# Runtime-conditional edge gathers for the trailing chunk octets in both layers, with a new arrival handshake on the Pool queue

A Trainium2 kernel in raw Bass, reviewed for correctness before it was run.

## The reference

~~~python
import numpy as np
import jax
import jax.numpy as jnp
def _softmax(x, axis=-1):
    return jax.nn.softmax(x, axis=axis)
def _gelu(x):
    return jax.nn.gelu(x, approximate=True)
def _silu(x):
    return jax.nn.silu(x)
def _sigmoid(x):
    return jax.nn.sigmoid(x)
def _layernorm(x, axis=-1, eps=1e-05):
    m = jnp.mean(x, axis=axis, keepdims=True)
    v = jnp.var(x, axis=axis, keepdims=True)
    return (x - m) / jnp.sqrt(v + eps)
def _scatter_add(tgt, idx, src, axis=0):
    return tgt.at[idx].add(src)
def _segment_sum(src, seg, n):
    return jax.ops.segment_sum(src, seg, n)
kernel_name = 'mk_gnn_preln_d2_gnn_r8_1e8d78'
def setup_inputs(seed: int=0):
    np.random.seed(seed)
    _w = jnp.asarray
    def _rec_inputs():
        import jax
        import jax.numpy as jnp
        _gk = jax.random.key(seed)
        x = -0.0001126 + 1 * jax.random.normal(jax.random.fold_in(_gk, 1), (3750, 256), jnp.float32)
        src = jax.random.randint(jax.random.fold_in(_gk, 2), (120000,), 0, 3750, jnp.int32)
        dst = jnp.minimum((3750 * jax.random.uniform(jax.random.fold_in(_gk, 3), (120000,)) ** 2.0).astype(jnp.int32), 29999)
        _o = jnp.argsort(dst, stable=True)
        src = src[_o]
        dst = dst[_o]
        edge_type_8 = jax.random.randint(jax.random.fold_in(_gk, 12), (120000,), 0, 8, jnp.int32)
        return (x, src, dst, edge_type_8)
    x, src, dst, edge_type_8 = _rec_inputs()
    def _L0_gnn_setup():
        import jax, jax.numpy as jnp
        import numpy as np
        N_NODES = 3750
        N_EDGES = 60000
        IN_FEAT = 256
        OUT_FEAT = 256
        N_RELS = 8
        N_HEADS = 4
        HEAD_DIM = OUT_FEAT // N_HEADS
        LEAKY_SLOPE = 0.2
        key = jax.random.key(seed)
        ks = jax.random.split(key, 8)
        inputs = jax.random.normal(ks[0], (N_NODES, IN_FEAT), dtype=jnp.float32)
        conv_weights = jax.random.normal(ks[1], (N_RELS, N_HEADS, IN_FEAT, HEAD_DIM), dtype=jnp.float32) * (1.0 / np.sqrt(IN_FEAT))
        attn_l = jax.random.normal(ks[2], (N_RELS, N_HEADS, HEAD_DIM), dtype=jnp.float32) * 0.1
        attn_r = jax.random.normal(ks[3], (N_RELS, N_HEADS, HEAD_DIM), dtype=jnp.float32) * 0.1
        h_bias = jax.random.normal(ks[4], (OUT_FEAT,), dtype=jnp.float32) * 0.02
        edge_src = jax.random.randint(ks[5], (N_EDGES,), 0, N_NODES, dtype=jnp.int32)
        edge_dst = jax.random.randint(ks[6], (N_EDGES,), 0, N_NODES, dtype=jnp.int32)
        edge_type = jax.random.randint(ks[7], (N_EDGES,), 0, N_RELS, dtype=jnp.int32)
        return {'inputs': inputs, 'conv_weights': conv_weights, 'attn_l': attn_l, 'attn_r': attn_r, 'h_bias': h_bias, 'edge_src': edge_src, 'edge_dst': edge_dst, 'edge_type': edge_type}
    _L0_gnn_all = _L0_gnn_setup()
    _L0_gnn_in = {k: v for k, v in _L0_gnn_all.items() if k in ('conv_weights', 'attn_l', 'attn_r', 'h_bias')}
    del _L0_gnn_all
    def _L1_gnn_setup():
        import jax, jax.numpy as jnp
        import numpy as np
        N_NODES = 2500
        N_EDGES = 80000
        D = 256
        N_RELS = 8
        N_BASES = 4
        LN_EPS = 1e-05
        key = jax.random.key(seed)
        ks = jax.random.split(key, 8)
        node_feats = jax.random.normal(ks[0], (N_NODES, D), dtype=jnp.float32)
        src = jax.random.randint(ks[1], (N_EDGES,), 0, N_NODES, dtype=jnp.int32)
        dst = jax.random.randint(ks[2], (N_EDGES,), 0, N_NODES, dtype=jnp.int32)
        edge_types = jax.random.randint(ks[3], (N_EDGES,), 0, N_RELS, dtype=jnp.int32)
        basis = jax.random.normal(ks[4], (N_BASES, D, D), dtype=jnp.float32) * (1.0 / np.sqrt(D))
        comp = jax.random.normal(ks[5], (N_RELS, N_BASES), dtype=jnp.float32) * (1.0 / np.sqrt(N_BASES))
        loop_w = jax.random.normal(ks[6], (D, D), dtype=jnp.float32) * (1.0 / np.sqrt(D))
        h_bias = jnp.zeros((D,), dtype=jnp.float32)
        ln_gamma = jnp.ones((D,), dtype=jnp.float32)
        ln_beta = jnp.zeros((D,), dtype=jnp.float32)
        return {'node_feats': node_feats, 'src': src, 'dst': dst, 'edge_types': edge_types, 'basis': basis, 'comp': comp, 'loop_w': loop_w, 'h_bias': h_bias, 'ln_gamma': ln_gamma, 'ln_beta': ln_beta}
    _L1_gnn_all = _L1_gnn_setup()
    _L1_gnn_in = {k: v for k, v in _L1_gnn_all.items() if k in ('basis', 'comp', 'loop_w', 'h_bias', 'ln_gamma', 'ln_beta')}
    del _L1_gnn_all
    return {'x': x, 'src': src, 'dst': dst, 'edge_type_8': edge_type_8, 'L0_gnn_conv_weights': _L0_gnn_in['conv_weights'], 'L0_gnn_attn_l': _L0_gnn_in['attn_l'], 'L0_gnn_attn_r': _L0_gnn_in['attn_r'], 'L0_gnn_h_bias': _L0_gnn_in['h_bias'], 'L1_gnn_basis': _L1_gnn_in['basis'], 'L1_gnn_comp': _L1_gnn_in['comp'], 'L1_gnn_loop_w': _L1_gnn_in['loop_w'], 'L1_gnn_h_bias': _L1_gnn_in['h_bias'], 'L1_gnn_ln_gamma': _L1_gnn_in['ln_gamma'], 'L1_gnn_ln_beta': _L1_gnn_in['ln_beta']}
def reference(x, src, dst, edge_type_8, L0_gnn_conv_weights, L0_gnn_attn_l, L0_gnn_attn_r, L0_gnn_h_bias, L1_gnn_basis, L1_gnn_comp, L1_gnn_loop_w, L1_gnn_h_bias, L1_gnn_ln_gamma, L1_gnn_ln_beta):
    import jax
    import jax.numpy as jnp
    def _L0_gnn_ref(inputs, conv_weights, attn_l, attn_r, h_bias, edge_src, edge_dst, edge_type):
        import jax, jax.numpy as jnp
        import numpy as np
        N_NODES = 3750
        N_EDGES = 60000
        IN_FEAT = 256
        OUT_FEAT = 256
        N_RELS = 8
        N_HEADS = 4
        HEAD_DIM = OUT_FEAT // N_HEADS
        LEAKY_SLOPE = 0.2
        feat_all = jnp.einsum('ni,rhid->rnhd', inputs, conv_weights)
        feat_src_e = feat_all[edge_type, edge_src]
        feat_dst_e = feat_all[edge_type, edge_dst]
        el = jnp.sum(feat_src_e * attn_l[edge_type], axis=-1)
        er = jnp.sum(feat_dst_e * attn_r[edge_type], axis=-1)
        e = jax.nn.leaky_relu(el + er, negative_slope=LEAKY_SLOPE)
        m = jax.ops.segment_max(e, edge_dst, num_segments=N_NODES)
        ex = jnp.exp(e - m[edge_dst])
        denom = jax.ops.segment_sum(ex, edge_dst, num_segments=N_NODES)
        alpha = ex / denom[edge_dst]
        h = jax.ops.segment_sum(alpha[..., None] * feat_src_e, edge_dst, num_segments=N_NODES)
        h = h.reshape(N_NODES, OUT_FEAT) + h_bias
        return h
    def _L1_gnn_ref(node_feats, src, dst, edge_types, basis, comp, loop_w, h_bias, ln_gamma, ln_beta):
        import jax, jax.numpy as jnp
        import numpy as np
        N_NODES = 2500
        N_EDGES = 80000
        D = 256
        N_RELS = 8
        N_BASES = 4
        LN_EPS = 1e-05
        W = jnp.einsum('rb,bio->rio', comp, basis)
        h_all = jnp.einsum('ni,rio->nro', node_feats, W)
        msgs = h_all[src, edge_types]
        agg = jax.ops.segment_sum(msgs, dst, num_segments=node_feats.shape[0])
        rgcn_out = agg + node_feats @ loop_w + h_bias
        h = jax.nn.gelu(rgcn_out + node_feats, approximate=False)
        mu = jnp.mean(h, axis=-1, keepdims=True)
        var = jnp.mean(jnp.square(h - mu), axis=-1, keepdims=True)
        return (h - mu) * jax.lax.rsqrt(var + LN_EPS) * ln_gamma + ln_beta
    h = jnp.maximum(_layernorm(x, axis=-1), 0.0)
    x = x + _L0_gnn_ref(h, L0_gnn_conv_weights, L0_gnn_attn_l, L0_gnn_attn_r, L0_gnn_h_bias, src, dst, edge_type_8)
    h = jnp.maximum(_layernorm(x, axis=-1), 0.0)
    x = x + _L1_gnn_ref(h, src, dst, edge_type_8, L1_gnn_basis, L1_gnn_comp, L1_gnn_loop_w, L1_gnn_h_bias, L1_gnn_ln_gamma, L1_gnn_ln_beta)
    return x
_drawn_inputs = setup_inputs
def setup_inputs(seed=0):
    import zlib
    import numpy as np
    out = dict(_drawn_inputs(seed))
    spreads = {'L1_gnn_h_bias': (0.0, 0.455), 'L1_gnn_ln_gamma': (1.0, 0.2), 'L1_gnn_ln_beta': (0.0, 0.1)}
    factors = {'L0_gnn_h_bias': 2.68}
    for name, (base, spread) in spreads.items():
        noise = np.random.default_rng([zlib.crc32(name.encode()), seed]).standard_normal(out[name].shape)
        drawn = base * np.exp(spread * noise) if base else spread * noise
        out[name] = jnp.asarray(drawn.astype(out[name].dtype))
    for name, factor in factors.items():
        out[name] = (out[name] * factor).astype(out[name].dtype)
    return out
~~~

## The kernel before

This version passed the check below.

Parts that the change does not touch are left out, as marked.

~~~python
from contextlib import ExitStack
import concourse.bass as bass
import numpy as np
from concourse import mybir
N, E, D, NREL, NH, HD = 3750, 120000, 256, 8, 4, 64
NB = 30
TAIL = N - (NB - 1) * 128
PAIRS = (E + NB * 255) // 256
CH = 2 * PAIRS
G = 32
GROUPS = [(k, min(G, CH - k)) for k in range(0, CH, G)]
KT = -(-CH // 128)
ER, EC = 125, 960
EP = E + 128
ROW0 = D + NH
FAR = 1048576.0
NEG = -1e30
CUT = 1e31
BIG = float(2.0**100)
F32, I32, BF16, FR = mybir.dt.float32, mybir.dt.int32, mybir.dt.bfloat16, mybir.dt.float32r
UPPER = -4096
ALU = mybir.AluOpType
ACT = mybir.ActivationFunctionType
AX = mybir.AxisListType.X
VE, TE = mybir.EngineType.DVE, mybir.EngineType.PE
class Queue:
    def __init__(self, sem, lag=0):
        self.items, self.sem, self.n, self.lag = [], sem, 0, lag
    def __call__(self, fn, *waits):
        if self.lag and self.n >= self.lag:
            waits = (*waits, (self.sem, self.n + 1 - self.lag))
        self.n += 1
        self.items.append((fn, waits, (self.sem, 1)))
        return (self.sem, self.n)
    def quiet(self, fn, *waits):
        self.items.append((fn, waits, None))
    def dma(self, stream, fn, *waits):
        stream[1] += 16
        self.items.append((fn, waits, (stream[0], 16)))
        return (stream[0], stream[1])
    def last(self):
        return (self.sem, self.n)
    def play(self, eng):
        seen = {}
        for fn, waits, inc in self.items:
            for w in waits:
                if w is not None and seen.get(w[0].num, 0) < w[1]:
                    eng.wait_ge(w[0], w[1])
                    seen[w[0].num] = w[1]
            ins = fn(eng)
            if inc is not None:
                ins.then_inc(inc[0], inc[1])
def program(nc, x, src, dst, et, w0, al, ar, hb0, basis, comp, loopw, hb1, gam, bet, out):
    tab0 = nc.dram_tensor("tab0", [NB * 128 * NREL, ROW0], F32).ap()
    tab1 = nc.dram_tensor("tab1", [NB * 128 * NREL, D], F32).ap()
    w1d = nc.dram_tensor("w1d", [128, 18 * 256], F32).ap()
    sdst = nc.dram_tensor("sdst", [EP, 1], F32).ap()
    skey = nc.dram_tensor("skey", [EP, 1], F32).ap()
    okey = nc.dram_tensor("okey", [E], F32).ap()
    place = nc.dram_tensor("place", [N, 1], F32).ap()
    dlt = nc.dram_tensor("dlt", [KT * 128, 128], BF16).ap()
    qd = nc.dram_tensor("qd", [KT * 128, 127], F32).ap()
    lastd = nc.dram_tensor("lastd", [1 + KT * 128], F32).ap()
    contd = nc.dram_tensor("contd", [KT * 128 + 1], F32).ap()
    maskd = nc.dram_tensor("maskd", [6, KT * 128], F32).ap()
    rtot = nc.dram_tensor("rtot", [ER], F32).ap()
    ctx = ExitStack()
    with ctx:
        def sb(name, shape, dt=F32):
            return ctx.enter_context(nc.sbuf_tensor(name, shape, dt))
        def sem(name):
            return ctx.enter_context(nc.semaphore(name))
        def stream(name):
            return [sem(name), 0]
        def over(name, shape, dt, at):
            return nc.alloc_sbuf_tensor_at(name, shape, dt, offset=at)[tuple(slice(None) for _ in shape)]
        X = sb("X", [128, NB, D])
        acc_at = nc.sbuf_base
        ACC = sb("ACC", [128, NB * ROW0])
        z_at = nc.sbuf_base
        Z = sb("Z", [128, 2 * G * ROW0])
        FE = Z[:, :].rearrange("p (s k f) -> p s k f", s=2, f=ROW0)
        ST = Z[:, 0:2 * NREL * ROW0].rearrange("p (s r f) -> p s r f", s=2, f=ROW0)
        z0 = 2 * NREL * ROW0
        W0 = Z[:, z0:z0 + 4096].rearrange("p (c n) -> p c n", c=2)
        BAS = Z[:, z0 + 4096:z0 + 6144].rearrange("p (c b o) -> p c b o", c=2, b=4)
        PRD = Z[:, z0 + 6144:z0 + 8192]
        OHZ = sb("OHZ", [128, 2 * G * 128])
        OH = OHZ[:, :].rearrange("p (s k d) -> p s k d", s=2, d=128)
        W1 = OHZ[:, 0:4608].rearrange("p (c n) -> p c n", c=2)
        ERB = ACC[:, 6656:6656 + NB * 32]
        DLB = OHZ[:, G * 128:].bitcast(BF16).rearrange("p (s k e) -> p s k e", s=2, e=128)
        ALR = (OHZ[:, 4800:6848], Z[:, z0 + 4096:z0 + 6144])
        DN, SN, TN, KN, JN = (OHZ[0:ER, EC * i:EC * (i + 1)] for i in range(5))
        TK = OHZ[:, 4800:5824].rearrange("p (t e) -> p t e", e=128)
        TL = OHZ[:, 5824:6848].rearrange("p (t e) -> p t e", e=128)
        H = OHZ[:, 6848:7360].rearrange("p (s f) -> p s f", s=2)
        HT = OHZ[:, 7360:7872].rearrange("p (s f) -> p s f", s=2)
        ER3 = sb("ER3", [128, 3, NB * 32], BF16)
        idb = sb("idb", [128, 128], BF16)
        DL = sb("DL", [128, KT * 128], BF16)
        KI = sb("KI", [128, KT * 128], I32)
        TD = sb("TD", [128, KT, 128])
# ... lines 104 to 111 left out
        WH = (over("wh0", [128, 2, 2048], FR, acc_at), over("wh1", [128, 2, 2304], FR, z_at + 4 * z0))
        WX = (over("wx0", [128, 2, 2048], FR, z_at + 4 * z0 + 32768), over("wx1", [128, 2, 2304], FR, z_at + 4 * z0 + 18432))
        HX = (over("hx0", [128, 2, 2, 256], FR, acc_at + 16384), over("hx1", [128, 2, 2, 256], FR, z_at + 4 * z0 + 36864))
        HM = [t[:, a:a + 512].rearrange("p (s f) -> p s f", s=2) for t, a in ((ACC, 5120), (OHZ, 5632))]
        MT = (ACC[:, 5632:7680], OHZ[:, 4608:5632])
# ... lines 117 to 129 left out
        nbf = sb("nbf", [128, NB])
        nbi = sb("nbi", [128, NB], I32)
        nch = sb("nch", [128, NB])
        inc = sb("inc", [128, NB])
        zer = sb("zer", [128, NB])
        bse = sb("bse", [128, NB])
# ... lines 136 to 138 left out
        off = sb("off", [128, KT])
        offi = sb("offi", [128, KT], I32)
        bkc = sb("bkc", [128, KT])
        bkt = sb("bkt", [KT, 128])
        b260 = sb("b260", [KT, 32], I32)
        b32 = sb("b32", [KT, 64], I32)
        ki7 = sb("ki7", [128, G], I32)
        TH = sb("TH", [128, G, NREL])
        ERM = sb("ERM", [128, G, 32])
        TLB = ERM[:, 0:16, :].rearrange("p k r -> p (k r)").bitcast(BF16).rearrange("p (t e) -> p t e", e=128)
        ERS = sb("ERS", [128, G * 4])
        EV = sb("EV", [128, G * 4])
        E2 = sb("E2", [128, G * 4])
        QQ = sb("QQ", [128, 129])
        FW = sb("FW", [128, 128])
        BW = sb("BW", [128, 128])
        MX = sb("MX", [128, 128])
        ZR = sb("ZR", [128, 128])
        EX = sb("EX", [128, 128])
        PK = sb("PK", [128, 2])
        RV = sb("RV", [1, 2, 128])
        MK = sb("MK", [1, 6, 128])
        MA = sb("MA", [128, 6, KT])
        MB = sb("MB", [128, 4, KT])
        MC = sb("MC", [128, 2, KT])
        sf = sb("sf", [1, 128])
        tb = sb("tb", [1, 128])
        CF = sb("CF", [1, 2, 128])
        CC = sb("CC", [128, 2])
        g4 = sb("g4", [1, 8, 4])
        sp4 = sb("sp4", [1, 4])
        F4 = sb("F4", [128, 4])
        nxi = sb("nxi", [ER, 1], I32)
        nxt = sb("nxt", [ER, 1])
        vio = sb("vio", [1, 1])
        flag = sb("flag", [1, 1], I32)
        qi = TH[0:ER, :, :].rearrange("p k r -> p (k r)").bitcast(I32).rearrange("p (a q) -> p a q", a=2)
        qf_ = ERM[0:ER, 0:16, :].rearrange("p k r -> p (k r)").rearrange("p (a q) -> p a q", a=4)
        qc = sb("qc", [ER, 8])
        qn = sb("qn", [ER, 2], I32)
        qs = FW[0:ER, 0:60].rearrange("p (a n) -> p a n", a=2)
        PB = [ctx.enter_context(nc.psum_tensor(f"PB{i}", [128, 512], F32)) for i in range(8)]
        V, S, P = (Queue(sem(f"s_{n}"), lag=2) for n in ("dve", "act", "pool"))
        T, Y = (Queue(sem(f"s_{n}")) for n in ("pe", "sp"))
        d_e, d_w, d_m = (stream(f"d_{n}") for n in ("edges", "weights", "misc"))
        d_a, d_b = stream("d_attn"), stream("d_basis")
        d_x = [stream(f"d_x{i}") for i in range(4)]
        d_key, d_dst, d_off, d_w1 = (stream(f"d_{n}") for n in ("key", "dst", "off", "w1"))
        d_dlt, d_mk, d_qd = stream("d_dlt"), stream("d_mk"), stream("d_qd")
        d_wj = [stream(f"d_wj{j}") for j in range(5)]
        d_m1, d_m2, d_m3, d_m4 = (stream(f"d_m{i}") for i in range(4))
        d_gm, d_gq = stream("d_gm"), stream("d_gq")
        d_dlb = [stream("d_dlb0"), stream("d_dlb1")]
        d_tab = [stream("d_tab0"), stream("d_tab1")]
        d_fe = [[stream(f"d_fe{i}{j}") for j in range(4)] for i in range(2)]
        d_out = stream("d_out")
        def v(fn, *w):
            return V(fn, V.last(), *w)
        zx = V(lambda e: e.memset(X[:, NB - 1, :], 0.0))
        zn = V(lambda e: e.memset(nxi[:, :], 1 << 20))
        full = (NB - 1) * 128
        got_x = {}
        def load_x(i, a, b):
            t = Y.dma(d_x[i], lambda e: e.dma_start(X[:, a:b, :], x[a * 128:b * 128, :].rearrange("(b p) f -> p b f", p=128)))
            got_x.update({k: t for k in range(a, b)})
        load_x(0, 0, 6)
        Y.dma(d_e, lambda e: e.dma_start(DN.bitcast(I32), dst.rearrange("(p c) -> p c", c=EC)))
        Y.dma(d_e, lambda e: e.dma_start(SN.bitcast(I32), src.rearrange("(p c) -> p c", c=EC)))
        Y.dma(d_e, lambda e: e.dma_start(nxi[0:ER - 1, :], dst[EC:E].rearrange("(p c) -> p c", c=EC)[:, 0:1]), zn)
        got_e = Y.dma(d_e, lambda e: e.dma_start(TN.bitcast(I32), et.rearrange("(p c) -> p c", c=EC)))
        load_x(1, 6, 14)
        load_x(2, 14, NB - 1)
# ... lines 211 to 238 left out
        def chunk_masks():
            i = MA[:, 0, :].bitcast(I32)
            v(lambda e: e.tensor_copy(i, kid[:, :]), consts)
            v(lambda e: e.tensor_scalar(i, i, G - 1, None, ALU.bitwise_and))
            v(lambda e: e.tensor_copy(MA[:, 1, :], i))
            v(lambda e: e.tensor_scalar(MC[:, 0, :], MA[:, 1, :], 0.0, None, ALU.is_gt))
            v(lambda e: e.tensor_scalar(MA[:, 1, :], MA[:, 1, :], G - 1.0, None, ALU.is_lt))
            v(lambda e: e.tensor_scalar(MA[:, 2, :], kid[:, :], CH - 1.0, None, ALU.not_equal))
            v(lambda e: e.tensor_tensor(MC[:, 1, :], MA[:, 1, :], MA[:, 2, :], ALU.mult))
        def norm_scale(a, b):
# ... lines 249 to 251 left out
            return v(lambda e: e.scalar_tensor_tensor(nmr[:, a:b], mv[:, a:b, 0], -1.0, rs[:, a:b], ALU.mult, ALU.mult))
        def split(raw, hi, rest, tmp, *waits):
            m = V(lambda e: e.tensor_scalar(tmp.bitcast(I32), raw.bitcast(I32), UPPER, None, ALU.bitwise_and), V.last(), *waits)
            a = S(lambda e: e.activation(hi, tmp, ACT.Copy), m)
            return a, v(lambda e: e.tensor_tensor(rest, raw, tmp, ALU.subtract))
# ... lines 257 to 302 left out
        def sort_if_needed(e):
# ... lines 304 to 322 left out
            def piece(i, second):
                link, done = chain(q_c[second], i * (28 if second else 26))
                e.dma_start(di, dst[bass.ds(i * ER, ER)].rearrange("(p o) -> p o", o=1)).then_inc(q_l[second], 16)
                e.dma_start(dr, dst[bass.ds(i * ER, ER)].rearrange("(o q) -> o q", o=1).to_broadcast([ER, ER]))\
                    .then_inc(q_l[second], 16)
                if second:
                    e.dma_start(key, okey[bass.ds(i * ER, ER)].rearrange("(p o) -> p o", o=1)).then_inc(q_l[second], 16)
                hold(q_l[second], (i + 1) * (48 if second else 32))
                e.indirect_dma_start(cnt, None, place, bass.IndirectOffsetOnAxis(ap=di, axis=0)).then_inc(q_g[second], 16)
                link(e.tensor_copy(dcf, di))
                link(e.tensor_copy(drf[:, 0:ER], dr))
# ... lines 334 to 346 left out
                if second:
                    link(e.tensor_tensor(pos, cnt, rank, ALU.add))
                    link(e.tensor_copy(qn[:, 1:2], pos))
                    at = bass.IndirectOffsetOnAxis(ap=qn[:, 1:2], axis=0)
                    e.indirect_dma_start(sdst, at, dcf, None).then_inc(q_p[second], 16)
                    e.indirect_dma_start(skey, at, key, None).then_inc(q_p[second], 16)
                    hold(q_p[second], (i + 1) * 32)
                hold(q_s[second], (i + 1) * 16)
                assert done[0] == (28 if second else 26), done
            with e.If(e.value_load(flag[0:1, 0:1], min_val=0, max_val=E) > 0):
                link, done = chain(q_a[0], 0)
                link(e.memset(drf, -1.0))
# ... lines 359 to 364 left out
                e.wait_ge(q_0, 16)
                with e.Fori(0, E // ER) as i:
                    piece(i, 0)
                e.dma_start(qs[:, 0, :], nodes).then_inc(q_0, 16)
# ... lines 369 to 385 left out
                e.wait_ge(q_0, 80)
                with e.Fori(0, E // ER) as i:
                    piece(i, 1)
        state = {}
        def edge_steps():
            k = V(lambda e: e.scalar_tensor_tensor(KN, SN.bitcast(I32), 8.0, TN.bitcast(I32), ALU.mult, ALU.add), got_e)
            f = V(lambda e: e.tensor_copy(JN, DN.bitcast(I32)), got_e)
            Y.dma(d_key, lambda e: e.dma_start(skey[0:E, 0].rearrange("(p c) -> p c", c=EC), KN), k)
            Y.dma(d_key, lambda e: e.dma_start(okey.rearrange("(p c) -> p c", c=EC), KN), k)
            Y.dma(d_dst, lambda e: e.dma_start(sdst[0:E, 0].rearrange("(p c) -> p c", c=EC), JN), f)
            yield
            pad = V(lambda e: e.memset(SN[0:1, 0:128], 0.0), k)
            pad2 = V(lambda e: e.memset(SN[0:1, 128:256], FAR), k)
            stored_k = Y.dma(d_key, lambda e: e.dma_start(skey[E:EP, 0].rearrange("(p c) -> p c", p=1), SN[0:1, 0:128]), pad)
            stored_d = Y.dma(d_dst, lambda e: e.dma_start(sdst[E:EP, 0].rearrange("(p c) -> p c", p=1), SN[0:1, 128:256]), pad2)
            state["minus"] = V(lambda e: e.memset(MK[0:1, 0, 0:1], -1.0))
            chunk_masks()
            V(lambda e: e.tensor_copy(stt[:, 0:1], zer[:, 0:1]), consts)
            for b in range(1, NB):
                v(lambda e, b=b: e.tensor_scalar(TN, JN, 128.0 * b, 0.0, ALU.is_lt, ALU.add,
                                                 accum_out=cnp[0:ER, b:b + 1]), f)
                if b % 2 == 0:
                    yield
            v(lambda e: e.tensor_copy(nxt[:, :], nxi[:, :]))
            v(lambda e: e.scalar_tensor_tensor(TN[:, 0:EC - 1], JN[:, 0:EC - 1], 0.0, JN[:, 1:EC], ALU.add, ALU.is_gt,
                                               accum_out=cnp[0:ER, 30:31]))
            v(lambda e: e.tensor_tensor(cnp[0:ER, 31:32], JN[:, EC - 1:EC], nxt[:, :], ALU.is_gt))
            m = T(lambda e: e.matmul(PB[5][:, 256:288], ones[0:ER, :], cnp[0:ER, 0:32], start=True, stop=True),
                  V.last(), consts, state["free5"])
            V(lambda e: e.tensor_copy(stt[:, 0:NB], PB[5][:, 256:256 + NB]), m)
            v(lambda e: e.memset(stt[:, NB:NB + 1], float(E)))
            V(lambda e: e.tensor_reduce(vio[:, :], PB[5][0:1, 286:288], AX, ALU.add), m)
            state["flag"] = v(lambda e: e.tensor_copy(flag[:, :], vio[:, :]))
            state["free5"] = V.last()
            v(lambda e: e.scalar_tensor_tensor(nbf[:, :], stt[:, 1:NB + 1], 255.0, stt[:, 0:NB], ALU.add, ALU.subtract))
            v(lambda e: e.tensor_copy(nbi[:, :], nbf[:, :]))
            v(lambda e: e.tensor_scalar(nbi[:, :], nbi[:, :], 8, 1, ALU.arith_shift_right, ALU.logical_shift_left))
            v(lambda e: e.tensor_copy(nch[:, :], nbi[:, :]))
            v(lambda e: e.tensor_tensor_scan(inc[:, :], nch[:, :], zer[:, :], 0.0, ALU.add, ALU.add))
            v(lambda e: e.tensor_tensor(bse[:, :], inc[:, :], nch[:, :], ALU.subtract))
            v(lambda e: e.scalar_tensor_tensor(bse[:, :], bse[:, :], -128.0, stt[:, 0:NB], ALU.mult, ALU.add))
            yield
            kb = kid[:, :].unsqueeze(2).to_broadcast([128, KT, NB])
            def over(t):
                return t[:, :].unsqueeze(1).to_broadcast([128, KT, NB])
            v(lambda e: e.tensor_tensor(t830[:, :, :], over(inc), kb, ALU.is_le))
            v(lambda e: e.tensor_reduce(bk[:, :], t830[:, :, :], AX, ALU.add))
            v(lambda e: e.tensor_tensor(t830[:, :, :], over(io30),
                                        bk[:, :].unsqueeze(2).to_broadcast([128, KT, NB]), ALU.is_equal))
            v(lambda e: e.tensor_tensor(t830[:, :, :], t830[:, :, :], over(bse), ALU.mult))
            v(lambda e: e.tensor_reduce(off[:, :], t830[:, :, :], AX, ALU.add))
            v(lambda e: e.scalar_tensor_tensor(off[:, :], kid[:, :], 128.0, off[:, :], ALU.mult, ALU.add))
            v(lambda e: e.tensor_scalar(off[:, :], off[:, :], float(E), None, ALU.min))
            o = v(lambda e: e.tensor_copy(offi[:, :], off[:, :]))
            v(lambda e: e.tensor_scalar(lo[:, :], bk[:, :], 128.0, None, ALU.mult))
            b_ = v(lambda e: e.tensor_scalar(bkc[:, :], bk[:, :], float(NB - 1), None, ALU.min))
            m = T(lambda e: e.transpose(PB[5][0:KT, 256:384], bkc[:, :], ident[:, :]), b_, consts, state["free5"])
            V(lambda e: e.tensor_copy(bkt[:, :], PB[5][0:KT, 256:384]), m)
            v(lambda e: e.tensor_scalar(b32[:, :], bkt[:, 0:128:2], float(ROW0), None, ALU.mult))
            v(lambda e: e.tensor_scalar(b260[:, :], b32[:, 1:64:2], 16, None, ALU.logical_shift_left))
            v(lambda e: e.tensor_tensor(b260[:, :], b260[:, :], b32[:, 0:64:2], ALU.bitwise_or))
            state["blocks"] = v(lambda e: e.tensor_scalar(b32[:, :], bkt[:, 0:128:2], 32.0, None, ALU.mult))
            state["free5"] = V.last()
            yield
            P.quiet(sort_if_needed, state["flag"], stored_d, stored_k)
            for t in range(KT):
                at = bass.IndirectOffsetOnAxis(ap=offi[:, t:t + 1], axis=0)
                P.dma(d_off, lambda e, t=t, at=at: e.indirect_dma_start(TD[:, t, :], None, sdst, at), o, stored_d)
                got = P.dma(d_off, lambda e, t=t, at=at: e.indirect_dma_start(TK[:, t, :], None, skey, at), o, stored_k)
            for _ in range(4):
                yield
            loc = V(lambda e: e.tensor_tensor(TL[:, :, :], TD[:, :, :],
                                              lo[:, :].unsqueeze(2).to_broadcast([128, KT, 128]), ALU.subtract), got)
            cl = v(lambda e: e.tensor_copy(TLB[:, :, :], TL[:, :, :]))
            state["dlt"] = Y.dma(d_dlt, lambda e: e.dma_start(dlt.rearrange("(t p) e -> p t e", p=128), TLB[:, :, :]), cl)
            state["td"], state["tk"] = got, None
            for t in range(KT):
                m1 = T(lambda e, t=t: e.transpose(PB[5][:, 256:384], TL[:, t, :], ident[:, :]), loc, state["free5"])
                m2 = T(lambda e, t=t: e.transpose(PB[5][:, 384:512], TK[:, t, :], ident[:, :]), got, state["free5"])
                V(lambda e, t=t: e.tensor_copy(DL[:, 128 * t:128 * t + 128], PB[5][:, 256:384]), m1, m2)
                state["free5"] = V(lambda e, t=t: e.tensor_copy(KI[:, 128 * t:128 * t + 128], PB[5][:, 384:512]), m2)
                yield
            state["edges"] = state["tk"] = V.last()
        def by_chunk(t):
            return t.rearrange("(t p) -> p t", p=128)
        def mask_steps():
            df, dl, dp, cn = (MB[:, i, :] for i in range(4))
            ga, gb, mf, mb, co, gr = (MA[:, i, :] for i in range(6))
            v(lambda e: e.tensor_copy(df, TD[:, :, 0]), state["td"])
            o = v(lambda e: e.tensor_copy(dl, TD[:, :, 127]))
            q = TK[:, :, 0:127]
            v(lambda e: e.tensor_tensor(q, TD[:, :, 0:127], TD[:, :, 1:128], ALU.subtract), state["tk"])
            d = v(lambda e: e.tensor_scalar(q, q, BIG, None, ALU.mult))
            Y.dma(d_m1, lambda e: e.dma_start(lastd[0:1].rearrange("(a b) -> a b", a=1), MK[0:1, 0, 0:1]), state["minus"])
            t = Y.dma(d_m1, lambda e: e.dma_start(by_chunk(lastd[1:1 + KT * 128]), dl), o)
            state["qd"] = Y.dma(d_qd, lambda e: e.dma_start(qd.rearrange("(t p) e -> p t e", p=128), q), d)
            t = Y.dma(d_m2, lambda e: e.dma_start(dp, by_chunk(lastd[0:KT * 128])), t)
            yield
            yield
            v(lambda e: e.tensor_tensor(co, df, dp, ALU.is_equal), t)
            o = V.last()
            Y.dma(d_m3, lambda e: e.dma_start(contd[KT * 128:].rearrange("(a b) -> a b", a=1), MK[0:1, 0, 0:1]), state["minus"])
            t = Y.dma(d_m3, lambda e: e.dma_start(by_chunk(contd[0:KT * 128]), co), o)
            t = Y.dma(d_m4, lambda e: e.dma_start(cn, by_chunk(contd[1:1 + KT * 128])), t)
# ... lines 490 to 500 left out
            for i in range(6):
                state["mk"] = Y.dma(d_mk, lambda e, i=i: e.dma_start(by_chunk(maskd[i]), MA[:, i, :]), o)
        def w1_steps():
            for c in range(2):
# ... lines 505 to 515 left out
        for c in range(2):
            Y.dma(d_w1, lambda e, c=c: e.dma_start(w1d[:, 2304 * c + 2048:2304 * c + 2304],
                                                   loopw.rearrange("(c p) o -> c p o", p=128)[c]))
        def table(layer, got_wts, norm, side=()):
            hx, hm, wh, wx = HX[layer], HM[layer], WH[layer], WX[layer]
            side = list(side)
# ... lines 522 to 529 left out
            def head(b):
# ... lines 531 to 535 left out
                t = PB[6 + s][:, 0:256]
                m = V(lambda e: e.tensor_scalar(hm[:, s, :].bitcast(I32), t.bitcast(I32), UPPER, None, ALU.bitwise_and),
                      tr[b], hi.get(b - 2))
                hi[b] = S(lambda e: e.activation(hx[:, 0, s, :], hm[:, s, :], ACT.Copy), m, free.get(("mm", b - 2)))
                cp[b] = v(lambda e: e.tensor_tensor(hx[:, 1, s, :], t, hm[:, s, :], ALU.subtract),
                          free.get(("mm", b - 2)))
            def product(b, o, n, parts, *waits):
                s, last = b % 2, None
                for i in range(2):
                    for c in range(2):
                        for u in range(2 - i):
                            last = T(lambda e, i=i, c=c, u=u: e.matmul(
                                o, hx[:, i, s, 128 * c:128 * c + 128], parts[u](c),
                                start=(i == 0 and c == 0 and u == 0), stop=(i == 1 and c == 1)),
                                hi[b], cp[b], *waits)
                return last
            def rows_of(b, j):
                s = b % 2
                m = product(b, PB[j][:, :], 512, [lambda c, w=w: w[:, c, 512 * j:512 * j + 512] for w in (wh, wx)],
                            *got_wts(j), free.get((j, b - 1)))
                o, i = ST[:, s, 2 * j:2 * j + 2, 0:D], PB[j][:, :].rearrange("p (r f) -> p r f", r=2)
                if j < 1:
                    free[(j, b)] = V(lambda e: e.tensor_copy(o, i), m, stored.get(b - 2))
                else:
                    free[(j, b)] = S(lambda e: e.activation(o, i, ACT.Copy), m, stored.get(b - 2))
            def tail(b):
                s = b % 2
                n = 64 if layer == 0 else 256
                m = product(b, PB[4][:, 0:n], n, [lambda c, w=w: w[:, c, :] if layer == 0 else w[:, c, 2048:2304]
                                                  for w in ((weh, wex) if layer == 0 else (wh, wx))],
                            *got_wts(4), free.get((4, b - 1)))
                free[("mm", b)] = m
                if layer == 0:
                    V(lambda e: e.tensor_copy(ST[:, s, :, D:ROW0], PB[4][:, 0:32].rearrange("p (r h) -> p r h", h=4)), m)
                    V(lambda e: e.tensor_copy(ERB[:, 32 * b:32 * b + 32], PB[4][:, 32:64]), m, *parts0(3), *parts0(4))
                    free[(4, b)] = V.last()
                else:
                    a = ACC[:, ROW0 * b:ROW0 * b + D]
                    V(lambda e: e.tensor_tensor(a, PB[4][:, 0:D], H[:, s, :], ALU.add), m, hh[b])
                    free[(4, b)] = V.last()
                    done[b] = v(lambda e: e.tensor_tensor(a, a, rows[:, 1, :], ALU.add))
                stored[b] = Y.dma(d_tab[s], lambda e: e.dma_start(
                    dst_tab[b], ST[:, s, :, 0:width]), free[(3, b)], V.last())
            stored = {}
            for b in range(2):
                relu(b)
            head(0)
            for j in range(4 + layer):
                got_wts(j)
            norm(2)
            for b in range(NB):
                rows_of(b, 0)
                rows_of(b, 1)
                if b + 1 < NB:
                    head(b + 1)
                rows_of(b, 2)
                rows_of(b, 3)
                tail(b)
                if b + 2 < NB:
                    relu(b + 2)
                norm(min(b + 3, NB - 1))
                if b >= 1:
                    for g in side:
                        next(g, None)
            for g in side:
                for _ in g:
                    pass
            return [stored[NB - 2], stored[NB - 1]], T.last(), S.last()
        state["free5"] = None
        stored, pe_done, act_done = table(0, parts0, first_norm, [edge_steps(), w1_steps()])
        ready_f = [*stored, pe_done, act_done, state["w1"], state["edges"], V.last(), (d_key[0], d_key[1]), (d_dst[0], d_dst[1])]
        for _ in mask_steps():
            pass
        for i in range(3):
            v(lambda e, i=i: e.tensor_copy(ER3[:, i, :], ERB))
            if i < 2:
                v(lambda e, i=i: e.tensor_tensor(ERB, ERB, ER3[:, i, :], ALU.subtract))
        ready0 = [state["dlt"], state["qd"], state["mk"], V.last()]
        NG = len(GROUPS)
        summed = {}
        def fetch(g, tab, width, *waits):
            k0, n = GROUPS[g]
            t = [None] * 4
            for k in range(n):
                at = bass.IndirectOffsetOnAxis(ap=KI[:, k0 + k:k0 + k + 1], axis=0)
                t[k // 8] = P.dma(d_fe[g % 2][k // 8], lambda e, k=k, at=at: e.indirect_dma_start(
                    FE[:, g % 2, k, 0:width], None, tab, at), summed.get((g - 2, k // 8)), *waits)
            return t
        places, banks, bank_free, pend = {}, (6, 7, 1), [None, None, None], []
        turn = 0
        def load_places(g):
            k0, n = GROUPS[g]
            top = (NB - 1) * ROW0
            def load(e):
                two = nc.values_load_multi_w_load_instructions(
                    b260[k0 // 128:k0 // 128 + 1, k0 % 128 // 4:(k0 % 128 + n) // 4], engines=[VE],
                    min_val=0, max_val=top << 16 | top)[1]
                places[g] = [nc.s_assert_within(e.snap(h), 0, top, skip_runtime_bounds_check_because=
                                                "a half is the offset of one of NB blocks")
                             for t in two for h in (t & 65535, t >> 16)]
            V.quiet(load)
        def flush():
            while pend:
                pend.pop(0)[1]()
        def pairs(g, first, end, width, slot, ready):
            nonlocal turn
            for q in range(first, end):
                j = turn % 3
                turn += 1
                while any(i == j for i, _ in pend):
                    pend.pop(0)[1]()
                p = PB[banks[j]][:, 0:width]
                for i in range(2):
                    k = 2 * q + i
                    m = T(lambda e, p=p, k=k, i=i: e.matmul(p, OH[:, slot, k, :], FE[:, g % 2, k, 0:width],
                                                            start=(i == 0), stop=(i == 1)),
                          *ready(k), bank_free[j])
                summed[g, q // 4] = m
                def add(q=q, p=p, m=m, j=j):
                    def go(e):
                        a = ACC[:, bass.ds(places[g][q], width)]
                        return e.tensor_tensor(a, a, p, ALU.add)
                    bank_free[j] = v(go, m)
                pend.append((j, add))
                yield
        ps_oh, ps_er = None, None
        dlb, oht, ohs, scaled, er_done = {}, {}, {}, {}, {}
        row_free, et_free, cf_free = None, None, None
        def load_targets(g, *waits):
            k0, n = GROUPS[g]
            dlb[g] = Y.dma(d_dlb[g % 2], lambda e: e.dma_start(
                DLB[:, g % 2, 0:n, :].rearrange("p k e -> p (k e)"),
                dlt[k0:k0 + n, :].rearrange("(o k) e -> o (k e)", o=1).to_broadcast([128, n * 128])), *waits)
        def turned(g):
            n = GROUPS[g][1]
            d = DLB[:, g % 2, 0:n, :].rearrange("p k e -> p (k e)")
            oht[g] = V(lambda e: e.tensor_scalar(d, d, kid[:, 0:1], None, ALU.is_equal), dlb[g])
        lanes = {}
        def load_lanes(g):
            k0, n = GROUPS[g]
            T.quiet(lambda e: lanes.update({g: nc.values_load_multi_w_load_instructions(
                b32[k0 // 128:k0 // 128 + 1, k0 % 128 // 2:(k0 % 128 + n) // 2], engines=[TE],
                min_val=0, max_val=(NB - 1) * 32)[1]}))
        def target_scores(g):
            n = GROUPS[g][1]
            for q in range(n // 2):
                for k in (2 * q, 2 * q + 1):
                    for i in range(3):
                        m = T(lambda e, q=q, k=k, i=i: e.matmul(
                            PB[2 + k // 16][:, 32 * (k % 16):32 * (k % 16) + 32], DLB[:, g % 2, k, :],
                            ER3[:, i, bass.ds(lanes[g][q], 32)], start=(i == 0), stop=(i == 2)), oht[g], ps_er)
                er_done[g, q // 8] = m
                yield
        def onehots(g, c):
            nonlocal ps_oh
            n = GROUPS[g][1]
            w = min(8, n - c)
            p = PB[0][:, :].bitcast(BF16)[:, 0:128 * w]
            for k in range(w):
# ... lines 695 to 720 left out
        got_mk, got_q = {}, {}
        def load_masks(g, *waits):
            k0, n = GROUPS[g]
            for i in range(6):
                got_mk[g] = Y.dma(d_gm, lambda e, i=i: e.dma_start(
                    MK[:, i, 0:4 * n].rearrange("p (h k) -> p h k", h=4),
                    maskd[i:i + 1, k0:k0 + n].unsqueeze(1).to_broadcast([1, 4, n])), *waits)
        def load_steps(g, *waits):
            k0, n = GROUPS[g]
            for h in range(4):
                got_q[g] = Y.dma(d_gq, lambda e, h=h: e.dma_start(QQ[n * h:n * h + n, 1:128], qd[k0:k0 + n, :]), *waits)
        def attend(g, fetched):
            nonlocal et_free, row_free, cf_free
# ... lines 734 to 757 left out
            L, B = RV[:, 0, 0:R], RV[:, 1, 0:R]
# ... lines 759 to 913 left out
        ready1 = [*stored, pe_done, act_done, V.last()]
        def onehot(g, *waits):
            k0, n = GROUPS[g]
            return V(lambda e: e.tensor_tensor(
                OH[:, g % 2, 0:n, :], DL[:, k0:k0 + n].unsqueeze(2).to_broadcast([128, n, 128]),
                iob[:, :].unsqueeze(1).to_broadcast([128, n, 128]), ALU.is_equal), *waits)
        summed.clear()
        got = {0: fetch(0, tab1, D, *ready1), 1: fetch(1, tab1, D, *ready1)}
# ... lines 922 to 958 left out
        Y.dma(d_out, lambda e: e.dma_start(out[full:N, :], X[0:TAIL, NB - 1, :]), o, p)
        Y.quiet(lambda e: e.wait_ge(d_out[0], d_out[1]))
        ctx.enter_context(nc.allow_non_contiguous_dma(reason="columns of at most 125 words"))
        block = ctx.enter_context(nc.Block())
# ... lines 963 to 977 left out
_INS = ['x', 'src', 'dst', 'edge_type_8', 'L0_gnn_conv_weights', 'L0_gnn_attn_l', 'L0_gnn_attn_r', 'L0_gnn_h_bias',
        'L1_gnn_basis', 'L1_gnn_comp', 'L1_gnn_loop_w', 'L1_gnn_h_bias', 'L1_gnn_ln_gamma', 'L1_gnn_ln_beta']
def kernel(**inputs):
# ... lines 981 to 984 left out
    for name in _INS:
        a = np.ascontiguousarray(inputs[name])
        arrays[f"in_{name}"] = a
        args.append(nc.dram_tensor(f"in_{name}", a.shape, mybir.dt.from_np(a.dtype), kind="ExternalInput").ap())
    o = nc.dram_tensor("out_0", (N, D), F32, kind="ExternalOutput").ap()
# ... lines 990 to 993 left out
~~~

## The change

The chunk table is sized for the worst case of 996 chunks, but the real number follows from the per-block edge counts and is often smaller. The change stores that number in `used` and keeps unconditional gathers for octets that start below the guaranteed minimum `SURE`. Each later octet is gathered under a Pool `If`, so octets holding only padding cost no DMA. Because a skipped octet raises no DMA semaphore, Pool waits for the gathers that did run and then raises `q_done`, which consumers wait on instead.

~~~diff
--- before.py
+++ after.py
@@ -6,8 +6,9 @@
 NB = 30
 TAIL = N - (NB - 1) * 128
 PAIRS = (E + NB * 255) // 256
 CH = 2 * PAIRS
+SURE = 2 * -(-E // 256)
 G = 32
 GROUPS = [(k, min(G, CH - k)) for k in range(0, CH, G)]
 KT = -(-CH // 128)
 ER, EC = 125, 960
@@ -171,8 +172,9 @@
         nxi = sb("nxi", [ER, 1], I32)
         nxt = sb("nxt", [ER, 1])
         vio = sb("vio", [1, 1])
         flag = sb("flag", [1, 1], I32)
+        used = sb("used", [1, 1], I32)
         qi = TH[0:ER, :, :].rearrange("p k r -> p (k r)").bitcast(I32).rearrange("p (a q) -> p a q", a=2)
         qf_ = ERM[0:ER, 0:16, :].rearrange("p k r -> p (k r)").rearrange("p (a q) -> p a q", a=4)
         qc = sb("qc", [ER, 8])
         qn = sb("qn", [ER, 2], I32)
@@ -421,8 +423,9 @@
             v(lambda e: e.tensor_copy(nbi[:, :], nbf[:, :]))
             v(lambda e: e.tensor_scalar(nbi[:, :], nbi[:, :], 8, 1, ALU.arith_shift_right, ALU.logical_shift_left))
             v(lambda e: e.tensor_copy(nch[:, :], nbi[:, :]))
             v(lambda e: e.tensor_tensor_scan(inc[:, :], nch[:, :], zer[:, :], 0.0, ALU.add, ALU.add))
+            v(lambda e: e.tensor_copy(used[:, :], inc[0:1, NB - 1:NB]))
             v(lambda e: e.tensor_tensor(bse[:, :], inc[:, :], nch[:, :], ALU.subtract))
             v(lambda e: e.scalar_tensor_tensor(bse[:, :], bse[:, :], -128.0, stt[:, 0:NB], ALU.mult, ALU.add))
             yield
             kb = kid[:, :].unsqueeze(2).to_broadcast([128, KT, NB])
@@ -612,15 +615,41 @@
                 v(lambda e, i=i: e.tensor_tensor(ERB, ERB, ER3[:, i, :], ALU.subtract))
         ready0 = [state["dlt"], state["qd"], state["mk"], V.last()]
         NG = len(GROUPS)
         summed = {}
+        d_some = {k0 + c: sem(f"d_some{k0 + c}") for k0, n in GROUPS for c in range(0, n, 8) if k0 + c >= SURE}
+        q_some, q_done = sem("q_some"), sem("q_done")
         def fetch(g, tab, width, *waits):
             k0, n = GROUPS[g]
-            t = [None] * 4
-            for k in range(n):
-                at = bass.IndirectOffsetOnAxis(ap=KI[:, k0 + k:k0 + k + 1], axis=0)
-                t[k // 8] = P.dma(d_fe[g % 2][k // 8], lambda e, k=k, at=at: e.indirect_dma_start(
-                    FE[:, g % 2, k, 0:width], None, tab, at), summed.get((g - 2, k // 8)), *waits)
+            t, late, layer = [None] * 4, [], 0 if width == ROW0 else 1
+            for c in range(0, n, 8):
+                s, stop = d_fe[g % 2][c // 8], min(c + 8, n)
+                def gather(e, k):
+                    at = bass.IndirectOffsetOnAxis(ap=KI[:, k0 + k:k0 + k + 1], axis=0)
+                    return e.indirect_dma_start(FE[:, g % 2, k, 0:width], None, tab, at)
+                def gather_used(e, c=c, stop=stop):
+                    with e.If(e.value_load(used[0:1, 0:1], min_val=0, max_val=CH) > k0 + c):
+                        for k in range(c, stop):
+                            gather(e, k).then_inc(d_some[k0 + c], 16)
+                free = summed.get((g - 2, c // 8))
+                if k0 + c < SURE:
+                    for k in range(c, stop):
+                        t[c // 8] = P.dma(s, lambda e, k=k: gather(e, k), free, *waits)
+                else:
+                    P.quiet(gather_used, free, *waits)
+                    late.append((k0 + c, 16 * (stop - c) * (layer + 1), c // 8))
+            if late:
+                def arrived(e):
+                    for k, count, _ in late:
+                        with e.If(e.value_load(used[0:1, 0:1], min_val=0, max_val=CH) > k):
+                            e.wait_ge(d_some[k], count)
+                            e.sem_inc(q_some, 1)
+                    e.sem_inc(q_done, 1)
+                P.quiet(arrived)
+                state["some"] = state.get("some", 0) + 1
+                for _, _, i in late:
+                    t[i] = (q_done, state["some"])
+            return t
             return t
         places, banks, bank_free, pend = {}, (6, 7, 1), [None, None, None], []
         turn = 0
         def load_places(g):
~~~

## The check

The check is the build for the chip, then a run in the instruction-level simulator with its race detector on. The run must end, and the outputs must be finite and agree with the reference within bounds. The ways it can end:

A. it passes
B. a data race: two accesses to the same memory (SBUF, PSUM or DRAM) that nothing orders, a PSUM bank conflict among them
C. a semaphore race: a wait that different increments can meet, or an increment or clear that is not ordered with a wait and can change what the wait sees
D. deadlock or hang: instructions wait on each other for ever, whether the build finds the cycle, the simulator stops, or the run times out
E. NaN or inf turns up in an output or on the way
F. wrong values: finite, but they differ from the reference by more than the check allows
G. a read of memory that was never written or still holds another tile's data, or an access out of bounds
H. the build refuses the kernel: no space, an operand or instruction that the hardware rules do not allow, or a check of the builder such as low-precision accumulation
I. the chip stops the program with an error

## The review, before the run

**Counts.** `PAIRS` is 127650 // 256 = 498, so `CH` = 996. `SURE` is 2·469 = 938. A sum of ceilings is never below the ceiling of the sum, so `used` lies in 938..996. That fits `min_val=0, max_val=CH`.

Conditional octets start at 944 and 952 (group 29), 960, 968, 976 and 984 (group 30), and 992 (group 31, four chunks). The `d_some` comprehension makes exactly these seven keys. Octet 936 starts below 938 and stays unconditional. The test `used > k0 + c` gathers a partly used octet whole.

**`d_some` counts.** Layer 0 adds 8·16 = 128 per octet (64 for octet 992), and `arrived` waits for 16·(stop−c)·1. Layer 1 adds the same again and waits for twice that. The condition reads the same `used` both times, so counts agree on either branch. Each wait needs every increment issued so far. Layer 1 increments are issued by Pool after Pool's own layer 0 wait, so none can fill it early.

**`q_done`.** Pool alone raises it, once per fetch that has late octets: 1, 2, 3 in layer 0 and 4, 5, 6 in layer 1. `state["some"]` advances in the same queue order. The increment follows `e.wait_ge(d_some[k], count)` in Pool's program order, so it proves arrival. `q_some` has no waiter and is harmless.

**Reuse of FE.** `P.quiet(gather_used, free, *waits)` emits its waits before calling the function, hence outside the `If`. Pool therefore waits for `summed[g-2, c//8]` even when the gather is skipped, and `q_done` passes that order on. Scaling or score work on a skipped octet cannot overtake the older matmuls still reading it.

**`used`.** DVE writes it once in `edge_steps`. Pool reads it long after the waits of the first fetch, whose `ready_f` holds a later `V.last()`. `inc` is the same on all partitions and integral, so the int32 copy is exact.

**Stale contents (least trusted place).** A skipped octet leaves the rows of group g−2, possibly already scaled, plus four score columns. Every slot was filled at full width by earlier groups of the same layer, so nothing unwritten is read. Layer 1 reads only columns 0:D.

Padding chunks have `off` clamped to E, so their destinations are `FAR`. After subtracting `lo` = 3840 they match no one-hot lane. Their matmul adds 0 × finite to the block chosen by `bkc`, which is clamped to 29.

In layer 0 the stale scores enter the maximum of the `FAR` segment only. That segment is separate from every real node, because the step penalties and `co` compare destinations. Formerly all padding lanes shared key 0 and hence one score. Now they differ, and the carry between groups 30 and 31 can give a factor other than 1. That factor should land on no row, since its target is also `FAR`. The body of `attend` is not shown, so this is the remaining numeric doubt.

**Deadlock.** `arrived` blocks Pool only on DMAs it has already issued, which need no later Pool work. The conditions of gather and wait are identical.

**Closures.** `gather` captures only per-call values. `gather_used` binds `c` and `stop` as defaults, and `late` is per call. The second `return t` is dead code. Group 31 fills only `t[0]`, as before.

**Build.** Nine more semaphores leave the total under the 256 on the core, of which some are reserved. `used` takes a few bytes after the aliased regions whose offsets come from `acc_at` and `z_at`, so no overlay moves. `If` on `value_load` with indirect DMAs inside already appears in `sort_if_needed`, and gathers after a skipped `If` already worked. `e.sem_inc` is the one call not visible elsewhere in the shown code.

**PSUM.** Banks and matmul groups are untouched.

Chances: A 84%, B 3%, C 3%, D 2%, E 2%, F 2%, G 1%, H 3%, I 0%.

Forecast: A.

## The result

The version passed the check.

## An earlier try

An earlier version of this change failed with a semaphore race:

~~~text
SemaphoreRace: Pool (I-4560) waits for semaphore $159 d_some0 >= 128, which can be met by Pool (I-4486) (incremented it to 16), Pool (I-4489) (incremented it to 32), Pool (I-4492) (incremented it to 48), Pool (I-4495) (incremented it to 64), Pool (I-4498) (incremented it to 80), Pool (I-4501) (incremented it to 96), Pool (I-4504) (incremented it to 112), Pool (I-4507) (incremented it to 128) and also by Pool (I-4524) (incremented it to 144), Pool (I-4527) (incremented it to 160), Pool (I-4530) (incremented it to 176), Pool (I-4533) (incremented it to 192), Pool (I-4536) (incremented it to 208), Pool (I-4539) (incremented it to 224), Pool (I-4542) (incremented it to 240), Pool (I-4545) (incremented it to 256): on hardware the wait may pass after either.
~~~

From that version to this one:

~~~diff
--- before.py
+++ after.py
@@ -610,51 +610,50 @@
         for _ in mask_steps():
             pass
         for i in range(3):
             v(lambda e, i=i: e.tensor_copy(ER3[:, i, :], ERB))
             if i < 2:
                 v(lambda e, i=i: e.tensor_tensor(ERB, ERB, ER3[:, i, :], ALU.subtract))
         ready0 = [state["dlt"], state["qd"], state["mk"], V.last()]
         NG = len(GROUPS)
         summed = {}
-        d_some, some = [sem("d_some0"), sem("d_some1")], [0, 0, 0]
+        d_some = {k0 + c: sem(f"d_some{k0 + c}") for k0, n in GROUPS for c in range(0, n, 8) if k0 + c >= SURE}
         q_some, q_done = sem("q_some"), sem("q_done")
         def fetch(g, tab, width, *waits):
             k0, n = GROUPS[g]
             t, late, layer = [None] * 4, [], 0 if width == ROW0 else 1
             for c in range(0, n, 8):
                 s, stop = d_fe[g % 2][c // 8], min(c + 8, n)
                 def gather(e, k):
                     at = bass.IndirectOffsetOnAxis(ap=KI[:, k0 + k:k0 + k + 1], axis=0)
                     return e.indirect_dma_start(FE[:, g % 2, k, 0:width], None, tab, at)
                 def gather_used(e, c=c, stop=stop):
                     with e.If(e.value_load(used[0:1, 0:1], min_val=0, max_val=CH) > k0 + c):
                         for k in range(c, stop):
-                            gather(e, k).then_inc(d_some[layer], 16)
+                            gather(e, k).then_inc(d_some[k0 + c], 16)
                 free = summed.get((g - 2, c // 8))
                 if k0 + c < SURE:
                     for k in range(c, stop):
                         t[c // 8] = P.dma(s, lambda e, k=k: gather(e, k), free, *waits)
                 else:
                     P.quiet(gather_used, free, *waits)
-                    some[layer] += 16 * (stop - c)
-                    late.append((k0 + c, some[layer], c // 8))
+                    late.append((k0 + c, 16 * (stop - c) * (layer + 1), c // 8))
             if late:
                 def arrived(e):
                     for k, count, _ in late:
                         with e.If(e.value_load(used[0:1, 0:1], min_val=0, max_val=CH) > k):
-                            e.wait_ge(d_some[layer], count)
+                            e.wait_ge(d_some[k], count)
                             e.sem_inc(q_some, 1)
                     e.sem_inc(q_done, 1)
                 P.quiet(arrived)
-                some[2] += 1
+                state["some"] = state.get("some", 0) + 1
                 for _, _, i in late:
-                    t[i] = (q_done, some[2])
+                    t[i] = (q_done, state["some"])
             return t
             return t
         places, banks, bank_free, pend = {}, (6, 7, 1), [None, None, None], []
         turn = 0
         def load_places(g):
             k0, n = GROUPS[g]
             top = (NB - 1) * ROW0
             def load(e):
                 two = nc.values_load_multi_w_load_instructions(
~~~

## Which parts matter

Each of these was run through the same check:

- the change without its part at lines 616 to 622 (from `def fetch(g, tab, width, *waits):`) of the kernel before: passed the check

## Why

**The arrival semaphores.** The earlier try decides this place. It raised one semaphore per layer, `gather(e, k).then_inc(d_some[layer], 16)`, and waited for running totals. Group 29 (`k0` = 928) has two late octets, 944 and 952. Pool issues both before `arrived`, so sixteen gathers can be in flight on `d_some0` when the first wait, for 128, is reached.

The message names eight increments up to 128 and eight more up to 256, and says the wait can be met by either set. In issue order the first eight belong to octet 944 and the second eight to octet 952. A total below everything in flight does not say which gathers have landed.

This version keys the semaphore by octet: `gather(e, k).then_inc(d_some[k0 + c], 16)`. Layer 0 waits for 16·8 = 128 (64 for octet 992), and layer 1 for twice that. At each wait the threshold equals every increment issued so far, so no subset can reach it. Eight gathers may share one semaphore because only their full total is awaited.

The layer 1 increments cannot fill the layer 0 wait. Pool issues them after that wait in its own order, and both waits test the same `used`, which is written once.

**The relay.** `e.sem_inc(q_done, 1)` follows every `e.wait_ge(d_some[k], count)` in Pool's order. It runs on both branches, so a consumer's `(q_done, state["some"])` is reached even when all octets of a fetch are skipped. Moving that increment inside an `If` would leave consumers waiting when the octet is skipped (not run).

**Waits outside the branch.** `Queue.play` emits `eng.wait_ge(w[0], w[1])` before `ins = fn(eng)`, so the wait on `free` precedes the `If`. If it sat inside a skipped branch, `q_done` would no longer imply that the matmuls of group g−2 had finished with the slot. If it were recorded in `seen`, later waits could also be dropped wrongly (not run).

**The bound.** `SURE` = 938 and the sum of per-block ceilings cannot be below it, and the last unconditional octet starts at 936. The conditional starts are 944 to 992, seven keys. The untaken case leaves `d_fe` consistent, because `P.dma`, which advances the stream count, is not called for late octets.

**Skipped slots.** Late octets exist only in groups 29, 30 and 31. Group 30 overlays group 28, and group 29 overlays group 27, both unconditional. Group 31 has only four chunks, which overlay octet 928 of group 29, also unconditional. The bytes are therefore always written. Skipped chunks start at edge E, where `sdst` holds `FAR`, so their one-hot columns are zero and the stale rows add nothing as long as they are finite.

**What is not settled.** The run with `fetch` left as it was passed, so the rest of the change passes this check by itself. It says nothing about the conditional gathers.

The earlier message lists increments from octet 952, which indicates `used` > 952 on the data of that run. No run prints `used`. If the 30 block remainders are spread evenly, about 967 is expected, so octets 984 and 992 are very probably skipped (an estimate, not run). The treatment of stale scores in `attend` lies in left-out lines and is supported only by the pass on this data. Whether `q_some` does anything cannot be told; no wait on it is printed.

## On a chip

The per-octet full-count waits agree with the Trainium skill's page "DMA: Bandwidth & Descriptors", which says that only the full count shows the data has landed and that a semaphore must be 0 at its first DMA use. That the new semaphores stand at zero on every launch, and that the Pool branches cost less than the gathers they save, rests on nothing shown. The pass also covers only the branch pattern of the data it ran.

## The review in hindsight

The forecast was right. The deciding step was the counting under "`d_some` counts": "Each wait needs every increment issued so far." That is the property the earlier try lacked, and the review checked it for both layers, for octet 992 and for the skipped branch. It also noticed that the waits are emitted outside the `If`.

One argument was weaker than it needed to be. For `used`, the review leaned on the first fetch's waits through `ready_f`, though the layer 0 fetch call is not printed. A printed line already orders it: the `offi` gathers on Pool wait for `o`, a later item of the same chained DVE sequence than the copy into `used`. Every gather of table rows comes after those in Pool's queue.

The remaining doubt about stale scores in `attend` was fairly marked as unseen.

## What to carry to other kernels

When DMAs become conditional or share a semaphore, compare each wait's threshold with all increments that can have been issued on that semaphore by that moment; a running total below that sum can be a semaphore race even on a single issuing queue. Give each batch that is awaited separately while another can be in flight its own semaphore, and wait for its full count. The version with one semaphore per octet passed where one semaphore per layer failed. Test the increments and the wait against the same runtime condition, and raise the signal to consumers on both branches.
